# A change to a kernel

A Trainium2 kernel in raw Bass. Each change is traced through the code before it is run; then its result is given, and at the end why.

## The inputs

From the reference program:

~~~python
kernel_name = 'mk_decoder_postln_d2_seqx_r4_793a3d'
~~~

The reference program's inputs, by name, type and shape:

~~~text
x: float32 [16, 100, 256]
ctx_1024: float32 [16, 361, 256]
mask_BxS2_bf1: bool [16, 361]
L0_attn_Wq: float32 [256, 1024]
L0_attn_bq: float32 [1024]
L0_attn_Wk: float32 [256, 256]
L0_attn_bk: float32 [256]
L0_attn_Wv: float32 [256, 1024]
L0_attn_bv: float32 [1024]
L0_attn_sink_scalars: float32 [64, 1, 1]
L0_attn_v_nulls: float32 [64, 16]
L0_attn_Wo: float32 [256, 256]
L0_attn_bo: float32 [256]
L0_xattn_Wq: float32 [256, 256]
L0_xattn_bq: float32 [256]
L0_xattn_Wk: float32 [256, 256]
L0_xattn_bk: float32 [256]
L0_xattn_Wv: float32 [256, 256]
L0_xattn_bv: float32 [256]
L0_xattn_Wo: float32 [256, 256]
L0_xattn_bo: float32 [256]
L0_ffn_base_W: float32 [256, 256]
L0_ffn_base_b: float32 [256]
L0_ffn_disc_mu: float32 [8, 256]
L0_ffn_disc_sigma: float32 [8, 256]
L0_ffn_down_W: float32 [8, 256, 64]
L0_ffn_down_b: float32 [8, 64]
L0_ffn_up_W: float32 [8, 64, 256]
L0_ffn_up_b: float32 [8, 256]
L0_ffn_conv_W: float32 [8, 256, 256]
L0_ffn_conv_b: float32 [8, 256]
L1_attn_Wq: float32 [256, 256]
L1_attn_bq: float32 [256]
L1_attn_Wv: float32 [256, 256]
L1_attn_bv: float32 [256]
L1_attn_hyperplanes: float32 [17, 6]
L1_xattn_g_x: float32 [256]
L1_xattn_b_x: float32 [256]
L1_xattn_g_l: float32 [256]
L1_xattn_b_l: float32 [256]
L1_xattn_Wq: float32 [256, 1024]
L1_xattn_Wkv: float32 [256, 2048]
L1_xattn_Wout: float32 [1024, 256]
L1_xattn_g_o: float32 [256]
L1_xattn_b_o: float32 [256]
L1_ffn_Wr: float32 [256, 8]
L1_ffn_br: float32 [8]
L1_ffn_W1: float32 [8, 256, 1024]
L1_ffn_W2: float32 [8, 1024, 256]
~~~

## The kernel

This version passes the check below. Parts that the changes do not touch are left out, as marked.

~~~python
from contextlib import ExitStack
import concourse.bass as bass
import numpy as np
from concourse import mybir
F32 = mybir.dt.float32
U32 = mybir.dt.uint32
U8 = mybir.dt.uint8
BF16 = mybir.dt.bfloat16
ALU = mybir.AluOpType
ACT = mybir.ActivationFunctionType
AX = mybir.AxisListType.X
P = 128
NB, T, D = 16, 100, 256
KD = D // P
# ... lines 15 to 18 left out
SC = 361
EPS = 1e-5
# ... lines 21 to 23 left out
        self.eng, self.sem, self.per = eng, sem, per
    def start(self, i):
        self.base, self.n = i * self.per, 0
    def after(self, ins):
        ins.then_inc(self.sem, 1)
        self.n += 1
        self.eng.wait_ge(self.sem, self.base + self.n)
# ... lines 31 to 43 left out
    def sb(self, name, shape, dt=F32):
        return self.ctx.enter_context(self.nc.sbuf_tensor(f"{self.name}_{name}", shape, dt))
    def ps(self, name, shape):
        return self.ctx.enter_context(self.nc.psum_tensor(f"{self.name}_{name}", shape, F32))
    def sem(self, name):
        self.sems.append(self.nc.alloc_semaphore(f"{self.name}_{name}"))
        return self.sems[-1]
# ... lines 51 to 53 left out
    def want(self, name, shape, src, dt=F32):
        t = self.st.ctx.enter_context(self.st.nc.sbuf_tensor(f"{self.name}_{name}", shape, dt))
        self.pairs.append((t, src))
        return t
# ... lines 58 to 62 left out
    def wait(self, eng):
        eng.wait_ge(self.s_in, 16 * len(self.pairs))
# ... lines 65 to 79 left out
        first, last = isinstance(i, int) and i == 0, isinstance(i, int) and i == NB - 1
# ... lines 81 to 91 left out
        base = NB * len(self.fronts) + (NB - 1) * len(self.backs)
# ... lines 93 to 101 left out
        last = max(self.all.index(s) for s in self.fronts)
# ... lines 103 to 106 left out
def above(eng, sem, n):
    if not isinstance(n, int) or n > 0:
        eng.wait_ge(sem, n)
def over_batches(eng, body, apart=1):
# ... lines 111 to 116 left out
def parts(o):
    return [not isinstance(o, int) or 0 <= o + n < NB for n in (3, 2, 1, 0)]
# ... lines 119 to 126 left out
def self_attention(nc, X, ident, d, later):
# ... lines 128 to 130 left out
    with st:
        sb, ps, sem = st.sb, st.ps, st.sem
# ... lines 133 to 141 left out
        xs = sb("xs", [T, D])
        xT = sb("xT", [P, KD, T])
# ... lines 144 to 160 left out
        stats, mv, rs = sb("stats", [T, 6]), sb("mv", [T, 2]), sb("rs", [T, 2])
        eps = sb("eps", [T, 1])
        gap = sb("gap", [T, 1])
        pS = ps("pS", [P, 4, 512])
        pq = ps("pq", [P, 2, 512])
# ... lines 166 to 168 left out
        s_xs, s_xTp, s_xT = sem("xs_staged"), sem("xT_in_psum"), sem("xT_ready")
# ... lines 170 to 179 left out
        s_cTp, s_cT, s_y, s_yr = sem("ctxT_in_psum"), sem("ctxT_ready"), sem("y_in_psum"), sem("y_read")
        s_mv, s_rs, s_x = sem("ln_stats"), sem("ln_rstd"), sem("x_done")
        s_xb = sem("x_plus_bias")
# ... lines 183 to 186 left out
        with nc.Block() as block:
# ... lines 188 to 202 left out
                def x_turned(f):
                    pe.wait_ge(s_xs, f + 1)
                    above(pe, s_kT, f)
                    for k in range(KD):
                        last = nc.tensor.transpose(pk[:, k * T:(k + 1) * T], xs[:, k * P:(k + 1) * P],
                                                   ident[0:T, 0:T])
                    last.then_inc(s_xTp, 1)
# ... lines 210 to 345 left out
            def _(dv):
# ... lines 347 to 353 left out
                def k_roped(f):
# ... lines 355 to 362 left out
                    A = [ka[:, n].rearrange("p (h c) -> p h c", h=NH) for n in range(4)]
# ... lines 364 to 443 left out
                def normed(o):
                    dv.wait_ge(s_rs, o + 1)
                    nc.vector.tensor_scalar(X[0:T, o, :], y[:], mv[:, 0:1], rs[:, 1:2], ALU.subtract, ALU.mult)\
                        .then_inc(s_x, 1)
# ... lines 448 to 543 left out
                def rstd(o):
                    ac.wait_ge(s_mv, o + 1)
                    above(ac, s_x, o)
                    nc.scalar.activation(rs[:, 0:1], mv[:, 1:2], ACT.Ln, bias=eps[:, 0:1]).then_inc(s_a3, 1)
                    ac.wait_ge(s_a3, o + 1)
                    nc.scalar.activation(rs[:, 1:2], rs[:, 0:1], ACT.Exp, scale=-0.5).then_inc(s_rs, 1)
# ... lines 550 to 600 left out
            def _(po):
# ... lines 602 to 604 left out
                def q_roped(f):
# ... lines 606 to 611 left out
                    A = qa[:, :].rearrange("p (h c) -> p h c", c=DH // 2)
# ... lines 613 to 627 left out
                def body(o, par):
                    F, S, V, O = parts(o)
                    if O:
                        residual(o)
                    if F:
                        staged(o + 3)
                        q_roped(o + 3)
# ... lines 635 to 644 left out
def cross_attention(nc, X, ident, d, w, later):
# ... lines 646 to 654 left out
    NP = 4
    st = Stage(nc, "ca")
    with st:
        sb, ps, sem = st.sb, st.ps, st.sem
# ... lines 659 to 661 left out
        xs, xT = sb("xs", [T, D]), sb("xT", [P, KD, T])
# ... lines 663 to 674 left out
        stats, mv, rs, eps = sb("stats", [T, 6]), sb("mv", [T, 2]), sb("rs", [T, 2]), sb("eps", [T, 1])
        gap = sb("gap", [T, 1])
# ... lines 677 to 682 left out
        s_xs, s_qm = sem("xs_staged"), sem("q_masked")
        s_F, s_R = sem("side_filled"), sem("side_read")
# ... lines 685 to 687 left out
        s_xb, s_y, s_mv, s_ln, s_rs, s_x = (sem(n) for n in ("x_plus_bias", "y_ready", "ln_stats", "ln_log",
                                                             "ln_rstd", "x_done"))
        s_dv = sem("dve_chain")
        side = Side(SLOTS, s_F, s_R)
        with nc.Block() as block:
# ... lines 693 to 818 left out
            def _(dv):
                ch = Chain(dv, s_dv, 0)
                SET = 5
                def step(name, n, i, b):
# ... lines 823 to 830 left out
                    elif name in ("fv0", "fv1"):
                        dv.wait_ge(s_F, n + 1)
                        for c in ((0, 1) if name == "fv0" else (2,)):
                            ins = nc.vector.tensor_tensor(
# ... lines 835 to 838 left out
                    elif name == "bo":
# ... lines 840 to 843 left out
                        for q in range(2):
                            ins = nc.vector.tensor_tensor(
# ... lines 846 to 859 left out
                def normed(i):
                    dv.wait_ge(s_rs, i + 1)
                    nc.vector.tensor_scalar(X[0:T, i, :], y[:], mv[:, 0:1], rs[:, 1:2], ALU.subtract, ALU.mult)\
                        .then_inc(s_x, 1)
# ... lines 864 to 908 left out
            def _(ac):
                def step(name, n, i, b):
                    if name in ("fx", "bp"):
                        ac.wait_ge(s_F, n + 1)
                        dst = xT if name == "fx" else oT
                        nc.scalar.copy(dst[:, :, :].rearrange("p k t -> p (k t)"), pf[:, 0:KD * T]).then_inc(s_R, 1)
                    elif name in ("fc0", "fc1"):
                        ac.wait_ge(s_F, n + 1)
                        nc.scalar.copy(cT[:, int(name[-1]), :], pf[:, 0:SC]).then_inc(s_R, 1)
                    elif name in ("fk0", "fk1"):
                        e = int(name[-1])
                        ac.wait_ge(s_F, n + 1)
                        nc.scalar.activation(kT[b][:, e, :], pf[:, 0:SC], ACT.Identity, bias=bk[:, e:e + 1])\
                            .then_inc(s_R, 1)
                def rstd(i):
                    ac.wait_ge(s_mv, i + 1)
                    nc.scalar.activation(rs[:, 0:1], mv[:, 1:2], ACT.Ln, bias=eps[:, 0:1]).then_inc(s_ln, 1)
                    ac.wait_ge(s_ln, i + 1)
                    nc.scalar.activation(rs[:, 1:2], rs[:, 0:1], ACT.Exp, scale=-0.5).then_inc(s_rs, 1)
                def exps(i, m):
# ... lines 929 to 931 left out
                    for e in range(2):
                        ins = nc.scalar.activation(pr[m % NP][:, e, 0:SC], pS[0:T, 2 * (m % 2) + e, 0:SC], ACT.Exp,
                                                   bias=nm[m % 2][:, e:e + 1])
                    ins.then_inc(s_P, 1)
                def evac(n, quad, m):
                    ac.wait_ge(s_PTp, n + 1)
                    above(ac, s_AV, quad - 1)
                    nc.scalar.copy(pT[m % 4][:], pPT[:, :, 0:NC * T]).then_inc(s_PT, 1)
                def sums(i):
                    ac.wait_ge(s_AV, i * MQ + MQ)
                    nc.scalar.copy(avT[:, :, :].rearrange("p q t -> p (q t)"), pav[:, 0:4 * T]).then_inc(s_av, 1)
# ... lines 943 to 959 left out
                w.wait(ac)
# ... lines 961 to 971 left out
            def _(po):
                def stage(i):
                    if not isinstance(i, int) or i:
                        po.wait_ge(s_R, side.read_of(i - 1, "fx"))
                    nc.gpsimd.tensor_copy(xs[:], X[0:T, i, :]).then_inc(s_xs, 1)
                def residual(i, b):
                    nc.gpsimd.tensor_tensor(xb[b][:], X[0:T, i, :], bo[:], ALU.add).then_inc(s_xb, 1)
                def q_masked(i, b):
# ... lines 980 to 982 left out
                    for e in range(KD):
                        ins = nc.gpsimd.tensor_tensor(
                            qTm[b][:, e, :, :], qb[:, e, :].unsqueeze(1).broadcast_to([P, 2, T]),
                            odd[:, :].unsqueeze(2).broadcast_to([P, 2, T]), ALU.mult)
                    ins.then_inc(s_qm, 1)
# ... lines 988 to 993 left out
                w.wait(po)
                po.wait_ge(s_od, 1)
                q_masked(0, 0)
                ahead(1, 1)
                residual(0, 0)
                ahead(2, 0)
                residual(1, 1)
                ahead(3, 1)
                residual(2, 0)
                with po.Fori(0, (NB - 4) // 2) as j:
                    ahead(2 * j + 4, 0)
                    residual(2 * j + 3, 1)
                    ahead(2 * j + 5, 1)
                    residual(2 * j + 4, 0)
                po.wait_ge(s_x, NB - 2)
                residual(NB - 1, 1)
def adapter_operands(st, d):
# ... lines 1011 to 1017 stand in the diff
    w.wd = w.want("wd", [P, E, KD, R], d["L0_ffn_down_W"].rearrange("e (k p) n -> p e k n", p=P))
    w.wu = w.want("wu", [P, E, D], d["L0_ffn_up_W"].rearrange("e r n -> r e n"))
    w.bd = w.want("bd", [T, E, R], bcast(flat("L0_ffn_down_b"), T))
    w.bu = w.want("bu", [T, E, D], bcast(flat("L0_ffn_up_b"), T))
    w.bc = w.want("bc", [T, E, D], bcast(flat("L0_ffn_conv_b"), T))
# ... lines 1023 to 1029 stand in the diff
        wbT, wcT, wd, wu = w.wbT, w.wcT, w.wd, w.wu
        bd, bu, bc, bb = w.bd, w.bu, w.bc, w.bb
        sel, mu, sg = w.sel, w.mu, w.sg
# ... lines 1033 to 1060 stand in the diff
                sp.wait_ge(s_ix, 1)
                with nc.allow_non_contiguous_dma("16 indices to one row"):
                    sp.dma_start(ixr[:], ix[:, 0:1]).then_inc(s_ixr, 16)
                sp.wait_ge(s_ixr, 16)
            @block.tensor
# ... lines 1066 to 1087 stand in the diff
                n = 0
                for j, lhs in ((0, 1), (1, 0), (2, None)):
                    for k in range(KD):
                        a = ones[:, :] if lhs is None else momT[:, lhs * KD + k, :]
                        last = nc.tensor.matmul(pl[0:NB, 256:256 + E], a, tabT[:, j * KD + k, :],
# ... lines 1093 to 1248 stand in the diff
    w.wqT, w.wvT = (w.want(f"{n}T", [P, KD, D], rows(d[f"t_L1_attn_{n}"])) for n in ("Wq", "Wv"))
    w.bq, w.bv = w.want("bq", [P, KD], cols(d["L1_attn_bq"])), w.want("bv", [T, D], bcast(d["L1_attn_bv"], T))
    w.hmask = w.want("hmask", [P, HG], d["c_hmask"])
    w.hyp = w.want("hyp", [P, HG * NHP], d["t_hyperplanes"])
    w.hb = w.want("hb", [T, NHP], d["L1_attn_hyperplanes"][DH:DH + 1, :].broadcast_to([T, NHP]))
    w.pw = w.want("pw", [T, NH * NHP], d["c_pow2"])
    return w
def bucket_attention(nc, X, ident, d, w):
    NQ, HQ, NHP = 4, 4, 6
    NBK = 2 ** NHP
    SCALE = D ** -0.5
    SLOTS = [["fx"], ["fq"], ["fh"], ["fv", "bo"]]
    st = Stage(nc, "ba")
    with st:
        sb, ps, sem = st.sb, st.ps, st.sem
        wqT, wvT, bq, bv = w.wqT, w.wvT, w.bq, w.bv
        hmask, hyp, hb, pw = w.hmask, w.hyp, w.hb, w.pw
        xs, xT = sb("xs", [T, D]), sb("xT", [P, KD, T])
# ... lines 1267 to 1271 left out
        ones = sb("ones", [T, P], BF16)
        same = sb("same", [T, HQ, T])
        A = [sb(f"A{b}", [T, HQ, T]) for b in range(NQ)]
# ... lines 1275 to 1279 left out
        stats, mv, rs, eps = sb("stats", [T, 6]), sb("mv", [T, 2]), sb("rs", [T, 2]), sb("eps", [T, 1])
        gap = sb("gap", [T, 1])
# ... lines 1282 to 1286 left out
        s_xs, s_F, s_R = sem("xs_staged"), sem("side_filled"), sem("side_read")
# ... lines 1288 to 1290 left out
        s_mv, s_ln, s_rs, s_x = (sem(n) for n in ("ln_stats", "ln_log", "ln_rstd", "x_done"))
        s_dv, s_dq, s_df, s_pl = sem("setup_chain"), sem("quad_chain"), sem("step_chain"), sem("pool_chain")
        side = Side(SLOTS, s_F, s_R)
        with nc.Block() as block:
            @block.tensor
            def _(pe):
                def step(name, n, i, b):
                    if name == "fx":
                        pe.wait_ge(s_xs, i + 1)
# ... lines 1300 to 1323 left out
                    last.then_inc(s_F, 1)
# ... lines 1325 to 1381 left out
            def _(dv):
                SET = 5
                def step(name, n, i, b):
                    if name == "fq":
                        dv.wait_ge(s_F, n + 1)
                        for e in range(KD):
                            ins = nc.vector.tensor_scalar(qT[b][:, e, :], pf[:, e * T:(e + 1) * T], bq[:, e:e + 1],
# ... lines 1389 to 1420 left out
                def normed(i):
                    dv.wait_ge(s_rs, i + 1)
                    nc.vector.tensor_scalar(X[0:T, i, :], y[:], mv[:, 0:1], rs[:, 1:2], ALU.subtract, ALU.mult)\
                        .then_inc(s_x, 1)
# ... lines 1425 to 1470 left out
            def _(ac):
# ... lines 1472 to 1475 left out
                def rstd(i):
                    ac.wait_ge(s_mv, i + 1)
                    nc.scalar.activation(rs[:, 0:1], mv[:, 1:2], ACT.Ln, bias=eps[:, 0:1]).then_inc(s_ln, 1)
                    ac.wait_ge(s_ln, i + 1)
                    nc.scalar.activation(rs[:, 1:2], rs[:, 0:1], ACT.Exp, scale=-0.5).then_inc(s_rs, 1)
                def exps(i, m):
# ... lines 1482 to 1484 left out
                    for e in range(HQ):
                        ins = nc.scalar.activation(pr[m][:, e, :], A[m][:, e, :], ACT.Exp, bias=mx[m][:, e:e + 1])
# ... lines 1487 to 1491 left out
                def sums(i):
                    ac.wait_ge(s_AV, i * NQ + NQ)
                    nc.scalar.copy(avT[:, :, :].rearrange("p q t -> p (q t)"), pav[:, 0:NQ * T]).then_inc(s_av, 1)
# ... lines 1495 to 1559 left out
def latent_attention(nc, X, ident, d, w):
    DX = 64
    NE = NH * DX // P
    NC, SK = 4, SC + T
# ... lines 1564 to 1572 left out
        sb, ps, sem = st.sb, st.ps, st.sem
# ... lines 1574 to 1577 left out
        xs, cn = sb("xs", [T, D]), sb("cn", [P, 3, D])
# ... lines 1579 to 1587 left out
        xb, y0, y1, y2, y3 = (sb(n, [T, D]) for n in ("xb", "y0", "y1", "y2", "y3"))
        cst, cmv, crs = sb("cst", [P, 4, 6]), sb("cmv", [P, 4, 2]), sb("crs", [P, 2, 4])
        stats, mv, rs, eps = sb("stats", [T, 6]), sb("mv", [T, 2]), sb("rs", [T, 2]), sb("eps", [P, 1])
        gap = sb("gap", [T, 1])
# ... lines 1592 to 1596 left out
        s_xs, s_F, s_R = sem("xs_staged"), sem("side_filled"), sem("side_read")
# ... lines 1598 to 1601 left out
        s_xb, s_mv, s_ln, s_rs, s_x = (sem(n) for n in ("x_plus_bias", "ln_stats", "ln_log", "ln_rstd", "x_done"))
# ... lines 1603 to 1873 left out
                def rstd(i, r):
                    ac.wait_ge(s_mv, 2 * i + (r + 1))
                    nc.scalar.activation(rs[:, 0:1], mv[:, 1:2], ACT.Ln, bias=eps[0:T, 0:1]).then_inc(s_ln, 1)
                    ac.wait_ge(s_ln, 2 * i + (r + 1))
                    nc.scalar.activation(rs[:, 1:2], rs[:, 0:1], ACT.Exp, scale=-0.5).then_inc(s_rs, 1)
# ... lines 1879 to 1891 left out
                def sums(n, b, m):
                    ac.wait_ge(s_AV, n + 1)
                    nc.scalar.copy(oT[b][:, m, :], pav[:, m % 4, :]).then_inc(s_av, 1)
# ... lines 1895 to 1962 left out
    E = 8
# ... lines 1964 to 1968 left out
def routed_ffn(nc, X, ident, d, out, rows_in, rows_out, s_zero, w):
    E, F = 8, 1024
    KF = F // P
    st = Stage(nc, "rf")
    with st:
        sb, ps, sem = st.sb, st.ps, st.sem
# ... lines 1975 to 1982 left out
        with rt:
            wr, br, tri, ie, thr, blk = w.wr, w.br, w.tri, w.ie, w.thr, w.blk
            ones = rt.sb("ones", [T, T])
            xs, xT = rt.sb("xs", [T, D]), rt.sb("xT", [P, KD, T])
# ... lines 1987 to 1993 left out
            pt = rt.ps("pt", [P, 512])
            pl, pp = rt.ps("pl", [P, 512]), rt.ps("pp", [P, 512])
            s_xs, s_xTp, s_xT = rt.sem("xs_staged"), rt.sem("xT_in_psum"), rt.sem("xT_ready")
            s_l, s_lg, s_ex = rt.sem("logits_in_psum"), rt.sem("logits_ready"), rt.sem("exp_ready")
            s_oh, s_pp, s_ch = rt.sem("onehot_ready"), rt.sem("prefixes_in_psum"), rt.sem("dve_chain")
            with nc.Block() as block:
                @block.sync
                def _(sp):
                    for e in range(E):
                        sp.dma_start(w1[:, e], rows(d["L1_ffn_W1"][e])).then_inc(s_we[e], 16)
                        sp.dma_start(w2[:, e], rows(d["L1_ffn_W2"][e])).then_inc(s_we[e], 16)
# ... lines 2005 to 2024 left out
                def _(ac):
                    ac.wait_ge(s_lg, 1)
                    nc.scalar.activation(ex[:], lg[:], ACT.Exp, scale=-1.0).then_inc(s_ex, 1)
                    ac.wait_ge(s_ex, 1)
                @block.vector
                def _(dv):
# ... lines 2031 to 2061 left out
                    for s in (1, 2, 4, 8):
# ... lines 2063 to 2065 left out
                        src, n = dst, n + 1
# ... lines 2067 to 2069 left out
                    for s in (1, 2, 4):
                        dst = be[n % 2]
# ... lines 2072 to 2089 left out
                def _(po):
                    po.wait_ge(s_rt, 1)
                    po.wait_ge(s_zero, 16 * NBK)
                    for b in range(NB):
                        po.indirect_dma_start(rows_in[:, :], bass.IndirectOffsetOnAxis(ap=slot[:, b:b + 1], axis=0),
                                              X[0:T, b, :], None).then_inc(s_sc, 16)
                    po.wait_ge(s_sc, 16 * NB)
        bk = Stage(nc, "rb")
        with bk:
            xr = [bk.sb(f"xr{l}", [P, D]) for l in range(2)]
            xT = [bk.sb(f"xT{l}", [P, KD, P]) for l in range(2)]
# ... lines 2101 to 2105 left out
            s_st = [bk.sem(f"block_stored{l}") for l in range(2)]
            s_xTp, s_xT, s_h, s_g = (bk.sem(n) for n in ("xT_in_psum", "xT_ready", "h_in_psum", "gelu_ready"))
            s_gp, s_gT, s_y, s_yr = (bk.sem(n) for n in ("gT_in_psum", "gT_ready", "y_in_psum", "y_ready"))
            with nc.Block() as block:
# ... lines 2110 to 2123 left out
                def _(po):
                    def body(k, l, n):
                        above(po, s_xTp, k - 1)
                        po.dma_start(xr[l][:], rows_in[bass.ds(k * P, P), :]).then_inc(s_xr[l], 16)
                    for k in range(2):
                        body(k, k, 0)
                    with po.Fori(1, NBK // 2) as j:
                        body(2 * j, 0, j)
                        body(2 * j + 1, 1, j)
                @block.tensor
                def _(pe):
# ... lines 2135 to 2140 left out
                    def up(k, l, e):
# ... lines 2142 to 2156 left out
                    def down(k, e):
                        pe.wait_ge(s_gT, k + 1)
                        above(pe, s_yr, k)
                        for f in range(KF):
                            last = nc.tensor.matmul(py[:, 0:D], gT[:, f, :], w2[:, e, f, :],
                                                    start=f == 0, stop=f == KF - 1)
                        last.then_inc(s_y, 1)
                    def expert(k):
                        return pe.value_load(ebu[0:1, bass.ds(k, 1)], min_val=0, max_val=E - 1)
# ... lines 2166 to 2184 left out
                def _(ac):
                    def body(k):
                        ac.wait_ge(s_h, k + 1)
                        above(ac, s_gp, k)
                        nc.scalar.activation(g[:], ph[:, :, :].rearrange("p n c -> p (n c)"), ACT.Gelu).then_inc(s_g, 1)
                    body(0)
                    with ac.Fori(1, NBK) as k:
                        body(k)
# ... lines 2193 to 2223 left out
        with fn:
            y = fn.sb("y", [T, NB, D])
            st6, mv, rs, eps = fn.sb("st6", [T, NB, 6]), fn.sb("mv", [T, NB, 2]), fn.sb("rs", [T, 2, NB]), fn.sb("eps", [T, 1])
            s_ga, s_z, s_sm, s_mv = fn.sem("rows_gathered"), fn.sem("sums_ready"), fn.sem("stats_ready"), fn.sem("means_ready")
            s_ln, s_rs, s_x, s_out = fn.sem("log_ready"), fn.sem("rstd_ready"), fn.sem("x_done"), fn.sem("out_stored")
            s_gb = [fn.sem(f"gathered{b}") for b in range(4)]
            with nc.Block() as block:
                @block.gpsimd
                def _(po):
                    for b in range(NB):
                        po.indirect_dma_start(y[:, b, :], None, rows_out[:, :],
                                              bass.IndirectOffsetOnAxis(ap=slot[:, b:b + 1], axis=0))\
                            .then_inc(s_gb[b // 4], 16)
                @block.vector
                def _(dv):
                    nc.vector.memset(eps[:], EPS).then_inc(s_z, 1)
                    for b in range(NB):
                        if b % 4 == 0:
                            dv.wait_ge(s_gb[b // 4], 64)
                        nc.vector.scalar_tensor_tensor(out=X[0:T, b, :], in0=y[:, b, :], scalar=gate[:, b:b + 1],
                                                       in1=X[0:T, b, :], op0=ALU.mult, op1=ALU.add).then_inc(s_sm, 1)
                        if b:
                            dv.wait_ge(s_sm, b)
                            nc.vector.bn_stats(st6[:, b - 1, :], X[0:T, b - 1, :]).then_inc(s_mv, 1)
                    dv.wait_ge(s_sm, NB)
                    nc.vector.bn_stats(st6[:, NB - 1, :], X[0:T, NB - 1, :]).then_inc(s_mv, 1)
                    dv.wait_ge(s_mv, NB)
                    for b in range(NB):
                        nc.vector.bn_aggr(mv[:, b, :], st6[:, b, :]).then_inc(s_mv, 1)
                    dv.wait_ge(s_rs, 1)
                    for b in range(NB):
                        nc.vector.tensor_scalar(X[0:T, b, :], X[0:T, b, :], mv[:, b, 0:1], rs[:, 1, b:b + 1],
                                                ALU.subtract, ALU.mult).then_inc(s_x, 1)
                @block.scalar
                def _(ac):
                    ac.wait_ge(s_z, 1)
                    ac.wait_ge(s_mv, 2 * NB)
                    nc.scalar.activation(rs[:, 0, :], mv[:, :, 1], ACT.Ln, bias=eps[:, 0:1]).then_inc(s_ln, 1)
                    ac.wait_ge(s_ln, 1)
                    nc.scalar.activation(rs[:, 1, :], rs[:, 0, :], ACT.Exp, scale=-0.5).then_inc(s_rs, 1)
                @block.sync
                def _(sp):
                    o = out.rearrange("b t d -> t b d")
                    for b in range(0, NB, 4):
                        sp.wait_ge(s_x, b + 4)
                        sp.dma_start(o[:, b:b + 4, :], X[0:T, b:b + 4, :]).then_inc(s_out, 16)
                    sp.wait_ge(s_out, 16 * (NB // 4))
def build(nc, d, out):
# ... lines 2272 to 2274 left out
    with st:
        X = st.sb("X", [P, NB, D])
        ident, zero = st.sb("ident", [P, P]), st.sb("zero", [P, D])
        s_in = st.sem("x_loaded")
        s_z, s_zero = st.sem("zero_ready"), st.sem("rows_zeroed")
        with nc.Block() as block:
            @block.vector
            def _(dv):
                nc.vector.memset(zero[:], 0.0).then_inc(s_z, 1)
            @block.sync
            def _(sp):
                sp.dma_start(ident[:], d["c_ident"]).then_inc(s_in, 16)
                sp.dma_start(X[0:T, :, :], d["x"].rearrange("b t d -> t b d")).then_inc(s_in, 16)
                sp.wait_ge(s_z, 1)
                for k in range(NBK):
                    sp.dma_start(rows_in[k * P:(k + 1) * P, :], zero[:]).then_inc(s_zero, 16)
                sp.wait_ge(s_in, 32)
        route_in = router_operands(st, d)
        near = Stage(nc, "near")
        with near:
# ... lines 2295 to 2297 left out
            with far:
                latent_in = latent_operands(far, d)
                with mid:
                    adapter_in, bucket_in = adapter_operands(mid, d), bucket_operands(mid, d)
                    cross_attention(nc, X, ident, d, cross_in, (adapter_in, bucket_in, latent_in))
                    expert_adapter(nc, X, ident, d, adapter_in)
                    bucket_attention(nc, X, ident, d, bucket_in)
                latent_attention(nc, X, ident, d, latent_in)
        routed_ffn(nc, X, ident, d, out, rows_in, rows_out, s_zero, route_in)
def shape_constants():
    f = np.float32
    inv = (f(1.0) / (f(10000.0) ** (np.arange(0, DH, 2, dtype=f) / f(DH)))).astype(f)
    fr = (np.arange(T, dtype=f)[:, None] * inv[None, :]).astype(f)
    s, t = np.arange(T)[:, None], np.arange(T)[None, :]
    return {
        "c_cos": np.cos(fr).astype(f), "c_sin": np.sin(fr).astype(f),
# ... lines 2314 to 2320 stand in the diff
        "c_blocks": np.broadcast_to(np.arange(NBK, dtype=f)[None, :, None], (1, NBK, 8)).copy(),
        "c_ident": np.eye(P, dtype=f),
    }
def turned_weights(w):
    t = {f"t_{n}": np.swapaxes(np.asarray(w[n]), -1, -2)
         for n in ("L0_xattn_Wq", "L0_xattn_Wk", "L0_xattn_Wv", "L0_xattn_Wo", "L0_ffn_conv_W", "L0_ffn_base_W",
                   "L1_attn_Wq", "L1_attn_Wv")}
    h = np.asarray(w["L1_attn_hyperplanes"])
    t["t_hyperplanes"] = np.zeros((P, HG * h.shape[1]), h.dtype)
    for g in range(HG):
        t["t_hyperplanes"][g * DH:(g + 1) * DH, g * h.shape[1]:(g + 1) * h.shape[1]] = h[0:DH]
    return t
def kernel(**inputs):
    import concourse.bacc as bacc
    from concourse.bass_utils import run_bass_kernel_spmd
    nc = bacc.Bacc("TRN2", target_bir_lowering=False, num_devices=1)
# ... lines 2337 to 2347 left out
~~~

## The check

Each version is built for the chip and then run in the instruction-level simulator with its race detector on. The run must end, and the outputs must be finite and agree with the reference within bounds. A version can fail by a data race, a semaphore race, a deadlock, NaN or inf, wrong values, a read of memory that it has not written, or a refusal by the build. The simulator fills memory that was never written with NaN and refuses most reads of bytes that still belong to an earlier tile.

## Change 1, to the kernel above

~~~diff
--- before.py
+++ after.py
@@ -1011,7 +1011,7 @@
     E, R = 8, 64
     flat = lambda n: d[n].rearrange("e r -> (e r)")
     w = Operands(st, "ea")
-    w.sel = w.want("sel", [T, NB, NB], d["c_sel"])
+    w.sel = w.want("sel", [T, 4, 32], d["c_sel"])
     w.mu, w.sg = w.want("mu", [E, D], d["L0_ffn_disc_mu"]), w.want("sg", [E, D], d["L0_ffn_disc_sigma"])
     w.wcT = w.want("wcT", [P, E, KD, D], d["t_L0_ffn_conv_W"].rearrange("e (k p) n -> p e k n", p=P))
     w.wbT = w.want("wbT", [P, KD, D], rows(d["t_L0_ffn_base_W"]))
@@ -1023,7 +1023,8 @@
     w.bb = w.want("bb", [T, D], bcast(d["L0_ffn_base_b"], T))
     return w
 def expert_adapter(nc, X, ident, d, w):
-    E, R = 8, 64
+    E, R, NL = 8, 64, 4
+    NQ = NB // NL
     st = Stage(nc, "ea")
     with st:
         sb, ps, sem = st.sb, st.ps, st.sem
@@ -1033,28 +1034,22 @@
         xsq = sb("xsq", [T, NB, D])
         tab = sb("tab", [E, 3, D])
         tabT = sb("tabT", [P, 3 * KD, E])
-        mom, momT = sb("mom", [NB, 2 * D]), sb("momT", [P, 2 * KD, NB])
+        mom, momT = sb("mom", [P, 2 * D]), sb("momT", [P, 2 * KD, NB])
         ones = sb("ones", [P, NB])
         nl, top = sb("nl", [NB, E]), sb("top", [NB, E])
         ix, ixr = sb("ix", [NB, E], U32), sb("ixr", [1, NB], U32)
-        xs = [sb(f"xs{l}", [T, D]) for l in range(2)]
-        xT = [sb(f"xT{l}", [P, KD, T]) for l in range(2)]
-        hn = [sb(f"hn{l}", [T, P]) for l in range(2)]
-        hT = [sb(f"hT{l}", [P, T]) for l in range(2)]
-        an = [sb(f"an{l}", [T, D]) for l in range(2)]
-        aT = [sb(f"aT{l}", [P, KD, T]) for l in range(2)]
-        y0 = [sb(f"y0{l}", [T, D]) for l in range(2)]
-        y = [sb(f"y{l}", [T, D]) for l in range(2)]
-        stats = [sb(f"stats{l}", [T, 6]) for l in range(2)]
-        mv = [sb(f"mv{l}", [T, 2]) for l in range(2)]
-        rs = [sb(f"rs{l}", [T, 2]) for l in range(2)]
+        xT, aT = ([sb(f"{n}{l}", [P, KD, T]) for l in range(NL)] for n in ("xT", "aT"))
+        hn, hT = [sb(f"hn{l}", [T, P]) for l in range(NL)], [sb(f"hT{l}", [P, T]) for l in range(NL)]
+        an, xc, y = ([sb(f"{n}{l}", [T, D]) for l in range(NL)] for n in ("an", "xc", "y"))
+        stats, mv, rs = ([sb(f"{n}{l}", [T, m]) for l in range(NL)] for n, m in (("stats", 6), ("mv", 2), ("rs", 2)))
         eps = sb("eps", [T, 1])
         gap = sb("gap", [T, 1])
-        pt = [ps(f"pt{l}", [P, 512]) for l in range(2)]
-        pm, pl = ps("pm", [P, 512]), ps("pl", [P, 512])
+        pt, pc = [ps(f"pt{l}", [P, 512]) for l in range(NL)], [ps(f"pc{l}", [P, 512]) for l in range(NL)]
+        pm, pl, pq = pc[0], pc[1], pc[2]
         s_sq, s_tab, s_tabT, s_tabTr = sem("squares_ready"), sem("tables_ready"), sem("tablesT_in_psum"), sem("tablesT_read")
         s_m, s_mr, s_mT, s_mTr = sem("moments_in_psum"), sem("moments_read"), sem("momentsT_in_psum"), sem("momentsT_read")
         s_l, s_ix, s_ixr, s_dv = sem("losses_in_psum"), sem("indices_ready"), sem("indices_in_a_row"), sem("setup_chain")
+        s_bc = sem("biases_summed")
         with nc.Block() as block:
             @block.sync
             def _(sp):
@@ -1066,22 +1061,23 @@
             def _(pe):
                 w.wait(pe)
                 for part, src in ((0, X), (1, xsq)):
-                    if part:
-                        pe.wait_ge(s_sq, 1)
-                    for b in range(NB):
-                        last = nc.tensor.matmul(pm[0:NB, part * D:(part + 1) * D], sel[:, b, :], src[0:T, b, :],
-                                                start=b == 0, stop=b == NB - 1)
+                    for q in range(NQ):
+                        if part and q % 2 == 0:
+                            pe.wait_ge(s_sq, q // 2 + 1)
+                        for j in range(4):
+                            last = nc.tensor.matmul(pm[32 * j:32 * j + 32, part * D:(part + 1) * D], sel[:, q, :],
+                                                    src[0:T, 4 * q + j, :], start=q == 0, stop=q == NQ - 1)
+                    if not part:
+                        pe.wait_ge(s_tab, 1)
+                        for j in range(3):
+                            for k in range(KD):
+                                turned = nc.tensor.transpose(pl[:, (j * KD + k) * E:(j * KD + k + 1) * E],
+                                                             tab[:, j, k * P:(k + 1) * P], ident[0:E, 0:E])
+                        turned.then_inc(s_tabT, 1)
                 last.then_inc(s_m, 1)
-                pe.wait_ge(s_tab, 1)
-                for j in range(3):
-                    for k in range(KD):
-                        last = nc.tensor.transpose(pl[:, (j * KD + k) * E:(j * KD + k + 1) * E],
-                                                   tab[:, j, k * P:(k + 1) * P], ident[0:E, 0:E])
-                last.then_inc(s_tabT, 1)
                 pe.wait_ge(s_mr, 1)
                 for k in range(2 * KD):
-                    last = nc.tensor.transpose(pm[:, k * NB:(k + 1) * NB], mom[:, k * P:(k + 1) * P],
-                                               ident[0:NB, 0:NB])
+                    last = nc.tensor.transpose(pq[:, k * P:(k + 1) * P], mom[:, k * P:(k + 1) * P], ident[:, :])
                 last.then_inc(s_mT, 1)
                 pe.wait_ge(s_mTr, 1)
                 pe.wait_ge(s_tabTr, 1)
@@ -1093,156 +1089,200 @@
                                                 start=n == 0, stop=n == 3 * KD - 1)
                         n += 1
                 last.then_inc(s_l, 1)
+            @block.gpsimd
+            def _(po):
+                w.wait(po)
+                for l in range(NL):
+                    nc.gpsimd.memset(hn[l][:, R:P], 0.0)
+                nc.gpsimd.tensor_tensor(bc[:], bc[:], bb[:, :].unsqueeze(1).broadcast_to([T, E, D]), ALU.add)\
+                    .then_inc(s_bc, 1)
+                po.wait_ge(s_bc, 1)
             @block.vector
             def _(dv):
                 ch = Chain(dv, s_dv, 0)
                 ch.base, ch.n = 0, 0
-                nc.vector.tensor_tensor(xsq[:], X[0:T, :, :], X[0:T, :, :], ALU.mult).then_inc(s_sq, 1)
-                nc.vector.memset(eps[:], EPS)
-                nc.vector.memset(ones[:], 1.0)
-                for l in range(2):
-                    nc.vector.memset(hn[l][:, R:P], 0.0)
                 w.wait(dv)
                 ch.after(nc.vector.tensor_tensor(sg[:], sg[:], sg[:], ALU.mult))
                 ch.after(nc.vector.reciprocal(tab[:, 0, :], sg[:]))
                 ch.after(nc.vector.tensor_tensor(sg[:], mu[:], tab[:, 0, :], ALU.mult))
                 ch.after(nc.vector.tensor_scalar(tab[:, 1, :], sg[:], -2.0, None, ALU.mult))
+                nc.vector.memset(eps[:], EPS)
+                nc.vector.memset(ones[:], 1.0)
                 nc.vector.tensor_tensor(tab[:, 2, :], mu[:], sg[:], ALU.mult).then_inc(s_tab, 1)
-                dv.wait_ge(s_m, 1)
-                nc.vector.tensor_scalar(mom[:], pm[0:NB, :], 1.0 / T, None, ALU.mult).then_inc(s_mr, 1)
+                h = NB // 2
+                for q in range(2):
+                    nc.vector.tensor_tensor(xsq[:, q * h:(q + 1) * h, :], X[0:T, q * h:(q + 1) * h, :],
+                                            X[0:T, q * h:(q + 1) * h, :], ALU.mult).then_inc(s_sq, 1)
                 dv.wait_ge(s_tabT, 1)
                 nc.vector.tensor_copy(tabT[:, :, :].rearrange("p j e -> p (j e)"), pl[:, 0:3 * KD * E])\
                     .then_inc(s_tabTr, 1)
+                dv.wait_ge(s_m, 1)
+                nc.vector.tensor_scalar(mom[:], pm[:, :], 1.0 / T, None, ALU.mult).then_inc(s_mr, 1)
                 dv.wait_ge(s_mT, 1)
-                nc.vector.tensor_copy(momT[:, :, :].rearrange("p j e -> p (j e)"), pm[:, 0:2 * KD * NB])\
-                    .then_inc(s_mTr, 1)
-                ch.after(nc.vector.tensor_tensor(bc[:], bc[:], bb[:, :].unsqueeze(1).broadcast_to([T, E, D]), ALU.add))
+                for k in range(2 * KD):
+                    ins = nc.vector.tensor_copy(
+                        momT[:, k, :].rearrange("p (q j) -> p q j", j=4),
+                        pq[:, k * P:(k + 1) * P].rearrange("p (j q) -> p q j", j=4)[:, 0:NQ, :])
+                ins.then_inc(s_mTr, 1)
                 dv.wait_ge(s_l, 1)
                 ch.after(nc.vector.tensor_scalar(nl[:], pl[0:NB, 256:256 + E], -1.0, None, ALU.mult))
                 ch.after(nc.vector.max(top[:], nl[:]))
                 nc.vector.max_index(ix[:], top[:], nl[:]).then_inc(s_ix, 1)
                 dv.wait_ge(s_ix, 1)
-        pc = [ps(f"pc{l}", [P, 512]) for l in range(2)]
-        def over_pairs(eng, body):
-            body(-1)
-            with eng.Fori(0, NB // 2 - 1) as t:
-                body(t)
-            body(NB // 2 - 1)
-        def parts(t):
-            return [not isinstance(t, int) or t < NB // 2 - 1, not isinstance(t, int) or t >= 0]
-        s_xs = [sem(f"xs_staged{l}") for l in range(2)]
-        s_F = [sem(f"step_filled{l}") for l in range(2)]
-        s_R = [sem(f"step_read{l}") for l in range(2)]
-        s_ch = [sem(f"ln_chain{l}") for l in range(2)]
-        s_mv, s_ln, s_rs, s_x = ([sem(f"{n}{l}") for l in range(2)] for n in ("ln_stats", "ln_log", "ln_rstd", "x_done"))
-        NS = 6
+        s_xp, s_xT, s_dp, s_hn = sem("xT_in_psum"), sem("xT_ready"), sem("down_in_psum"), sem("down_ready")
+        s_hp, s_hT, s_up, s_an = sem("hT_in_psum"), sem("hT_ready"), sem("up_in_psum"), sem("up_ready")
+        s_ap, s_aT, s_yp, s_y = sem("aT_in_psum"), sem("aT_ready"), sem("conv_in_psum"), sem("y_ready")
+        s_xc, s_st, s_mv, s_ln, s_rs, s_x = (sem(n) for n in ("x_plus_bias", "ln_sums", "ln_stats", "ln_log",
+                                                               "ln_rstd", "x_done"))
+        def expert(eng, n):
+            return eng.value_load(ixr[0:1, n:n + 1], min_val=0, max_val=E - 1)
         with nc.Block() as block:
             @block.gpsimd
             def _(po):
-                def body(t):
-                    if parts(t)[0]:
-                        for l in range(2):
-                            above(po, s_F[l], NS * t + 1)
-                            nc.gpsimd.tensor_copy(xs[l][:], X[0:T, 2 * t + (l + 2), :]).then_inc(s_xs[l], 1)
-                over_pairs(po, body)
+                for n in range(NB):
+                    above(po, s_y, n - NL + 1)
+                    nc.gpsimd.tensor_tensor(xc[n % NL][:], X[0:T, n, :], bc[:, expert(po, n), :], ALU.add)\
+                        .then_inc(s_xc, 1)
             @block.tensor
             def _(pe):
-                def body(t):
-                    if not parts(t)[0]:
-                        return
-                    e = [pe.value_load(ixr[0:1, bass.ds(2 * t + (l + 2), 1)], min_val=0, max_val=E - 1)
-                         for l in range(2)]
-                    for s in range(NS):
-                        for l in range(2):
-                            if s == 0:
-                                pe.wait_ge(s_xs[l], t + 2)
-                            above(pe, s_R[l], NS * t + (NS + s))
-                            if s == 0:
-                                for k in range(KD):
-                                    last = nc.tensor.transpose(pt[l][:, k * T:(k + 1) * T], xs[l][:, k * P:(k + 1) * P],
-                                                               ident[0:T, 0:T])
-                            elif s == 1:
-                                for k in range(KD):
-                                    last = nc.tensor.matmul(pt[l][0:T, 256:256 + R], xT[l][:, k, :], wd[:, e[l], k, :],
-                                                            start=k == 0, stop=k == KD - 1)
-                            elif s == 2:
-                                last = nc.tensor.transpose(pt[l][:, 384:384 + T], hn[l][:, :], ident[0:T, 0:T])
-                            elif s == 3:
-                                last = nc.tensor.matmul(pt[l][0:T, 0:D], hT[l][0:R, :], wu[0:R, e[l], :],
-                                                        start=True, stop=True)
-                            elif s == 4:
-                                for k in range(KD):
-                                    last = nc.tensor.transpose(pt[l][:, 256 + k * T:256 + (k + 1) * T],
-                                                               an[l][:, k * P:(k + 1) * P], ident[0:T, 0:T])
-                            else:
-                                for k in range(KD):
-                                    last = nc.tensor.matmul(pc[l][0:T, 0:D], aT[l][:, k, :], wcT[:, e[l], k, :],
-                                                            start=False, stop=k == KD - 1)
-                            last.then_inc(s_F[l], 1)
-                        if s in (1, 3):
-                            for k in range(KD):
-                                nc.tensor.matmul(pc[s // 2][0:T, 0:D], xT[s // 2][:, k, :], wbT[:, k, :],
-                                                 start=k == 0, stop=False)
-                over_pairs(pe, body)
+                def x_turned(n):
+                    for k in range(KD):
+                        last = nc.tensor.transpose(pt[n % NL][:, k * T:(k + 1) * T], X[0:T, n, k * P:(k + 1) * P],
+                                                   ident[0:T, 0:T])
+                    last.then_inc(s_xp, 1)
+                def down(n, e):
+                    pe.wait_ge(s_xT, n + 1)
+                    for k in range(KD):
+                        last = nc.tensor.matmul(pt[n % NL][0:T, 256:256 + R], xT[n % NL][:, k, :], wd[:, e, k, :],
+                                                start=k == 0, stop=k == KD - 1)
+                    last.then_inc(s_dp, 1)
+                def h_turned(n):
+                    pe.wait_ge(s_hn, n + 1)
+                    nc.tensor.transpose(pt[n % NL][:, 384:384 + T], hn[n % NL][:, :], ident[0:T, 0:T]).then_inc(s_hp, 1)
+                def base(n):
+                    o = n // NL % 2 * D
+                    for k in range(KD):
+                        nc.tensor.matmul(pc[n % NL][0:T, o:o + D], xT[n % NL][:, k, :], wbT[:, k, :],
+                                         start=k == 0, stop=False)
+                def up(n, e):
+                    pe.wait_ge(s_hT, n + 1)
+                    nc.tensor.matmul(pt[n % NL][0:T, 0:D], hT[n % NL][0:R, :], wu[0:R, e, :], start=True, stop=True)\
+                        .then_inc(s_up, 1)
+                def a_turned(n):
+                    pe.wait_ge(s_an, n + 1)
+                    for k in range(KD):
+                        last = nc.tensor.transpose(pt[n % NL][:, 256 + k * T:256 + (k + 1) * T],
+                                                   an[n % NL][:, k * P:(k + 1) * P], ident[0:T, 0:T])
+                    last.then_inc(s_ap, 1)
+                def conv(n, e):
+                    o = n // NL % 2 * D
+                    pe.wait_ge(s_aT, n + 1)
+                    for k in range(KD):
+                        last = nc.tensor.matmul(pc[n % NL][0:T, o:o + D], aT[n % NL][:, k, :], wcT[:, e, k, :],
+                                                start=False, stop=k == KD - 1)
+                    last.then_inc(s_yp, 1)
+                for l in range(NL):
+                    x_turned(l)
+                for q in range(NQ):
+                    lanes = range(q * NL, (q + 1) * NL)
+                    e = [expert(pe, n) for n in lanes]
+                    for n in lanes:
+                        down(n, e[n % NL])
+                    for n in lanes:
+                        h_turned(n)
+                        above(pe, s_y, n - 2 * NL + 1)
+                        base(n)
+                    for n in lanes:
+                        up(n, e[n % NL])
+                    for n in lanes:
+                        a_turned(n)
+                    for n in lanes:
+                        if n + NL < NB:
+                            x_turned(n + NL)
+                    for n in lanes:
+                        conv(n, e[n % NL])
             @block.scalar
             def _(ac):
-                def body(t):
-                    front, tail = parts(t)
-                    for s in (0, 2, 4):
-                        for l in range(2):
-                            if not front:
-                                continue
-                            ac.wait_ge(s_F[l], NS * t + (NS + s + 1))
-                            if s == 2:
-                                nc.scalar.activation(hT[l][0:R, :], pt[l][0:R, 384:384 + T], ACT.Relu)\
-                                    .then_inc(s_R[l], 1)
-                            else:
-                                o, dst = (0, xT[l]) if s == 0 else (256, aT[l])
-                                nc.scalar.copy(dst[:, :, :].rearrange("p k t -> p (k t)"),
-                                               pt[l][:, o:o + KD * T]).then_inc(s_R[l], 1)
-                        for l in range(2):
-                            if s == 0 and tail:
-                                ac.wait_ge(s_mv[l], t + 1)
-                                nc.scalar.activation(rs[l][:, 0:1], mv[l][:, 1:2], ACT.Ln, bias=eps[:, 0:1])\
-                                    .then_inc(s_ln[l], 1)
-                                ac.wait_ge(s_ln[l], t + 1)
-                                nc.scalar.activation(rs[l][:, 1:2], rs[l][:, 0:1], ACT.Exp, scale=-0.5)\
-                                    .then_inc(s_rs[l], 1)
+                def x_read(n):
+                    ac.wait_ge(s_xp, n + 1)
+                    nc.scalar.copy(xT[n % NL][:, :, :].rearrange("p k t -> p (k t)"), pt[n % NL][:, 0:KD * T])\
+                        .then_inc(s_xT, 1)
+                def h_read(n):
+                    ac.wait_ge(s_hp, n + 1)
+                    nc.scalar.activation(hT[n % NL][0:R, :], pt[n % NL][0:R, 384:384 + T], ACT.Relu).then_inc(s_hT, 1)
+                def a_read(n):
+                    ac.wait_ge(s_ap, n + 1)
+                    nc.scalar.copy(aT[n % NL][:, :, :].rearrange("p k t -> p (k t)"), pt[n % NL][:, 256:256 + KD * T])\
+                        .then_inc(s_aT, 1)
+                def rstd(n):
+                    l = n % NL
+                    ac.wait_ge(s_mv, n + 1)
+                    nc.scalar.activation(rs[l][:, 0:1], mv[l][:, 1:2], ACT.Ln, bias=eps[:, 0:1]).then_inc(s_ln, 1)
+                    ac.wait_ge(s_ln, n + 1)
+                    nc.scalar.activation(rs[l][:, 1:2], rs[l][:, 0:1], ACT.Exp, scale=-0.5).then_inc(s_rs, 1)
                 nc.scalar.preload_act_table_set("natural_log_exp_and_others")
-                over_pairs(ac, body)
+                for l in range(NL):
+                    x_read(l)
+                for q in range(NQ):
+                    lanes = range(q * NL, (q + 1) * NL)
+                    for n in lanes:
+                        h_read(n)
+                    for n in lanes:
+                        if q:
+                            rstd(n - NL)
+                    for n in lanes:
+                        a_read(n)
+                    for n in lanes:
+                        if n + NL < NB:
+                            x_read(n + NL)
+                for n in range(NB - NL, NB):
+                    rstd(n)
             @block.vector
             def _(dv):
-                def body(t):
-                    front, tail = parts(t)
-                    if front:
-                        e = [dv.value_load(ixr[0:1, bass.ds(2 * t + (l + 2), 1)], min_val=0, max_val=E - 1)
-                             for l in range(2)]
-                        for l in range(2):
-                            dv.wait_ge(s_F[l], NS * t + (NS + 2))
-                            nc.vector.tensor_tensor(hn[l][:, 0:R], pt[l][0:T, 256:256 + R], bd[:, e[l], :], ALU.add)\
-                                .then_inc(s_R[l], 1)
-                    if tail:
-                        for l in range(2):
-                            dv.wait_ge(s_rs[l], t + 1)
-                            nc.vector.tensor_scalar(X[0:T, 2 * t + l, :], y[l][:], mv[l][:, 0:1], rs[l][:, 1:2],
-                                                    ALU.subtract, ALU.mult).then_inc(s_x[l], 1)
-                    if not front:
-                        return
-                    for l in range(2):
-                        dv.wait_ge(s_F[l], NS * t + (NS + 4))
-                        nc.vector.tensor_tensor(an[l][:], pt[l][0:T, 0:D], bu[:, e[l], :], ALU.add).then_inc(s_R[l], 1)
-                    for l in range(2):
-                        dv.wait_ge(s_F[l], NS * t + (NS + 6))
-                        nc.vector.tensor_tensor(y0[l][:], pc[l][0:T, 0:D], bc[:, e[l], :], ALU.add).then_inc(s_R[l], 1)
-                        dv.wait_ge(s_R[l], NS * t + (NS + 6))
-                        nc.vector.tensor_tensor(y[l][:], y0[l][:], X[0:T, 2 * t + (l + 2), :], ALU.add)\
-                            .then_inc(s_ch[l], 1)
-                        dv.wait_ge(s_ch[l], 2 * t + 3)
-                        nc.vector.bn_stats(stats[l][:], y[l][:]).then_inc(s_ch[l], 1)
-                        dv.wait_ge(s_ch[l], 2 * t + 4)
-                        nc.vector.memset(gap[:], 0.0)
-                        nc.vector.bn_aggr(mv[l][:], stats[l][:]).then_inc(s_mv[l], 1)
-                over_pairs(dv, body)
+                def down_read(n, e):
+                    dv.wait_ge(s_dp, n + 1)
+                    nc.vector.tensor_tensor(hn[n % NL][:, 0:R], pt[n % NL][0:T, 256:256 + R], bd[:, e, :], ALU.add)\
+                        .then_inc(s_hn, 1)
+                def up_read(n, e):
+                    dv.wait_ge(s_up, n + 1)
+                    nc.vector.tensor_tensor(an[n % NL][:], pt[n % NL][0:T, 0:D], bu[:, e, :], ALU.add).then_inc(s_an, 1)
+                def conv_read(n):
+                    o = n // NL % 2 * D
+                    dv.wait_ge(s_yp, n + 1)
+                    dv.wait_ge(s_xc, n + 1)
+                    nc.vector.tensor_tensor(y[n % NL][:], pc[n % NL][0:T, o:o + D], xc[n % NL][:], ALU.add)\
+                        .then_inc(s_y, 1)
+                def sums(n):
+                    dv.wait_ge(s_y, n + 1)
+                    nc.vector.bn_stats(stats[n % NL][:], y[n % NL][:]).then_inc(s_st, 1)
+                def means(n):
+                    dv.wait_ge(s_st, n + 1)
+                    nc.vector.memset(gap[:], 0.0)
+                    nc.vector.bn_aggr(mv[n % NL][:], stats[n % NL][:]).then_inc(s_mv, 1)
+                def normed(n):
+                    dv.wait_ge(s_rs, n + 1)
+                    nc.vector.tensor_scalar(X[0:T, n, :], y[n % NL][:], mv[n % NL][:, 0:1], rs[n % NL][:, 1:2],
+                                            ALU.subtract, ALU.mult).then_inc(s_x, 1)
+                for q in range(NQ + 1):
+                    lanes = range(q * NL, (q + 1) * NL)
+                    if q < NQ:
+                        e = [expert(dv, n) for n in lanes]
+                        for n in lanes:
+                            down_read(n, e[n % NL])
+                    if q:
+                        for n in lanes:
+                            sums(n - NL)
+                        for n in lanes:
+                            means(n - NL)
+                    if q < NQ:
+                        for n in lanes:
+                            up_read(n, e[n % NL])
+                    if q:
+                        for n in lanes:
+                            normed(n - NL)
+                    if q < NQ:
+                        for n in lanes:
+                            conv_read(n)
 def bucket_operands(st, d):
     NHP = 6
     w = Operands(st, "ba")
@@ -2314,7 +2354,7 @@
         "c_causal": np.where(s <= t, 0.0, -BIG).astype(f),
         "c_hmask": (np.arange(P)[:, None] // DH == np.arange(HG)[None, :]).astype(f),
         "c_odd": (np.arange(P)[:, None] // DH % 2 == np.arange(2)[None, :]).astype(f),
-        "c_sel": np.broadcast_to(np.eye(NB, dtype=f), (T, NB, NB)).copy(),
+        "c_sel": np.broadcast_to(np.eye(4, 32, dtype=f), (T, 4, 32)).copy(),
         "c_pow2": np.tile((2.0 ** np.arange(6)).astype(f), (T, NH)),
         "c_tri": (s < t).astype(f), "c_experts": np.broadcast_to(np.arange(8, dtype=f), (T, NB, 8)).copy(),
         "c_thresholds": np.broadcast_to(P * np.arange(NTH, dtype=f), (T, 8, NTH)).copy(),
~~~

### Trace

1. The diff, in order.
 - `sel` goes from [T,NB,NB] to [T,4,32]. `NL = 4` and `NQ = 4` are added.
 - `mom` becomes [P,2D]. The lanes go from 2 to 4, `xs` and `y0` go, and `xc` comes.
 - PSUM becomes `pt` x4 and `pc` x4, with `pm, pl, pq = pc[0], pc[1], pc[2]`. `s_bc` is new.
 - PE setup: the moments go to four 32-partition groups, the table transposes move between the two parts, and the `mom` transposes go to `pq` with the full `ident`.
 - A Pool setup block clears `hn` and sums `bc` with `bb`.
 - DVE setup: `xsq` in two halves, `mom` over 128 partitions, and `momT` filled by four strided copies.
 - The main block is unrolled, with single semaphores (`s_xp` to `s_x`) in place of per-lane ones.
 - `c_sel` becomes `np.eye(4, 32)` broadcast.

2. Do the moment matmuls compute the right sums? `sel[:, q, :]` is [100,32] with ones in column q only. `src[0:T, 4 * q + j, :]` is [100,256]. For q=0, j=0, batch 0 lands on partition 0. For q=1, j=2, batch 6 lands on partition 65. For q=3, j=3, batch 15 lands on partition 99. Batch 4q+j sits at row 32j+q. The output starts are 0, 32, 64 and 96, which the Trainium skill's TensorE page gives as legal column tiles.

3. Do the interleaved starts destroy sums? Each `start=q == 0` covers one quadrant of bank `pc[0]`. The Trainium skill's PSUM page confines a clear to the bank and the quadrants written, so group j=1 leaves j=0 alone. Part 1 starts after part 0 has issued its last accumulation; it clears bits, not data. All 32 rows of each quadrant are written, zeros included, so `pm[:, :]` holds no NaN from unwritten bytes.

4. Setup semaphores. `xsq` halves post `s_sq` 1 and 2. PE waits for 1 at q=0, which needs batches 0 to 7, and for 2 at q=2, which needs batches 8 to 15. DVE posts `s_tab` before `xsq`, and PE waits for it between the parts; DVE then waits `s_tabT` after the `xsq` work. No cycle appears. `s_m` is on the last part-1 matmul, and DVE waits for 1 before reading `pm`.

5. The transpose of `mom`: input [128,128] per k, `ident[:, :]` is [128,128], output `pq[:, k * P:(k + 1) * P]`, k=0..3, 512 fp32 columns, exactly one bank. Column k·128+32j+q then holds batch 4q+j.

6. Do the copies into `momT` agree in shape? The destination is `momT[:, k, :].rearrange("p (q j) -> p q j", j=4)`: 16 columns, so [128,4,4] with dim 1 = q and dim 2 = j. The source is `pq[:, k * P:(k + 1) * P]`, rearranged with `j=4` and sliced `[:, 0:NQ, :]`. Its 128 columns with j=4 give q=32; taken in the order p, j, q, the view is [128,4,32]. In that order the slice `[:, 0:NQ, :]` applies to dim 1, which is j with extent 4, and 0:4 keeps all of it. The result in that order is [128,4,32], 128 elements per partition, against 16 in the destination. In that order this holds for k=0, 1, 2 and 3 alike, and nothing later in the expression narrows the last dim.

7. Could the mismatch be harmless? A `tensor_copy` is elementwise; in that order, 128 source elements have no place in 16 destination elements, and neither dim has extent 1 to broadcast. The shapes are static Python values, so in that order a shape check at build sees 4 by 32 against 4 by 4. If it were let through, 128 elements could not fill `momT[:, k, :]` correctly: either a write count that disagrees with the destination pattern, or a write past the 16 columns, or the first 16 source entries in j, q order (row 0..15 of quadrant 0, mostly zeros) and so wrong routing.

8. PSUM: 4 `pt` plus 4 `pc`, each 2 KiB, is 8 banks, the whole 16 KiB. It fits, provided that no other PSUM tensor is open; the three aliases add none.

9. SBUF: per lane now 800+800+512+400+3·1024+40 = 5624 bytes, four lanes 22496. Before, per lane 1024+800+512+400+1024+800+1024+1024+40 = 6648, two lanes 13296. Growth is about 9.2 KB, less 512 for `sel`. The total cannot be formed because the other declarations are left out.

10. `bc`: Pool adds `bb` in place and ends with `po.wait_ge(s_bc, 1)` before the Block closes; the readers of `bc` are in the next Block. `hn[l][:, R:P]` is cleared by Pool in the same earlier Block. Both are covered.

11. Main block reuse. `xc[0]` for n=4 is guarded by `above(po, s_y, 1)`, after `conv_read(0)`. `base(8)` writes half 0 of `pc[0]` after `s_y` >= 1. `x_read(4)` overwrites `xT[0]` after `a_read(0)`, which follows `base(0)` on PE. For n=15 the `s_y` threshold is 8, posted by `conv_read(7)`. In these, byte reuse closes.

12. Is one bank touched by two engines at once? `x_turned(4)` writes `pt[0]` columns 0 to 199 while `a_read(0)` may read columns 256 to 455; PE waits for no `s_aT` between `a_turned` and `x_turned`. `base(4)` writes `pc[0]` half 1 while DVE may still be reading half 0 for n=0. The columns are disjoint, the bank and quadrants are the same. The Trainium skill's PSUM page says such pairs collide, so this is a possible second fault, dependent on timing and met only when the program runs.

13. Weighing. The bank overlap of step 12 depends on the schedule. If the order of step 6 holds, its operand mismatch is certain and comes when the instruction is constructed, before anything runs. The forecast is that the build stops at the `tensor_copy` from `pq` into `momT`, with [128,4,32] against [128,4,4].

Verdict before the run: the build refuses it (chance of passing: 4 in 100).

### Result

The version failed with a data race.

~~~text
PsumBankConflict: PSUM bank conflict (core 0): PE WRITE(ea_pt0) and the earlier Activation READ(ea_pt0) both use PSUM bank 0, partitions 0-31, and nothing orders them: the earlier instruction is Activation instruction #890 and engine PE is only synchronized with Activation instructions through #889.
Prior Instruction I-5651 : ACT TensorCopy wait:S[ea_aT_in_psum]>=1 out=[dt.float32@ea_aT0_set:[[200, 128], [1, 200]]] in=[dt.float32@ea_pt0_set+256:[[512, 128], [1, 200]]]  update:S[ea_aT_ready]++1
Current Instruction I-4891 :  PE Matmult out=[dt.float32@ea_pt0_set:[[512, 128], [1, 100]]] in=[dt.float32@io_ident_set:[[128, 100], [1, 100]], dt.float32@io_X_set+1024:[[4096, 100], [1, 128]]] start_tensor_calc=True stop_tensor_calc=True is_transpose=True tile_size=(128, 128) tile_position=(0, 0) 
~~~

## Why change 1 failed

Another version passed the same check. Against the failing version (the hunks that bear on the fault; 4 others are left out):

~~~diff
--- before.py
+++ after.py
@@ -1190,17 +1188,16 @@
                         down(n, e[n % NL])
                     for n in lanes:
                         h_turned(n)
-                        above(pe, s_y, n - 2 * NL + 1)
+                        above(pe, s_y, n - NL + 1)
                         base(n)
                     for n in lanes:
                         up(n, e[n % NL])
                     for n in lanes:
                         a_turned(n)
                     for n in lanes:
+                        conv(n, e[n % NL])
                         if n + NL < NB:
                             x_turned(n + NL)
-                    for n in lanes:
-                        conv(n, e[n % NL])
             @block.scalar
             def _(ac):
                 def x_read(n):
~~~

The message pairs `a_read(0)` with `x_turned(4)`. The activation copy waits for `S[ea_aT_in_psum]>=1` and reads `ea_pt0` from column 256. The PE transpose reads `io_X` at offset 1024 = 4·256, batch 4, and writes `ea_pt0` columns 0 to 99. PE issues `a_turned(0)` to `a_turned(3)` and then `x_turned(n + NL)`, which has no wait. PE's last wait on ScalarE's work was `pe.wait_ge(s_hT, n + 1)` in `up`, which reaches `h_read(3)`, likely #889. `a_read(0)` follows it as #890. The columns are disjoint but the bank and partitions are the same.

The rule is on the Trainium skill's PSUM page: two engines may not touch one bank and quadrant at once, whatever the columns. The message applies it.

The repair puts `conv(n, e[n % NL])` directly before `x_turned(n + NL)`. Its `pe.wait_ge(s_aT, n + 1)` then orders the read of each lane before the write. This is a cure. The kernel before the change was protected by `above(pe, s_R[l], NS * t + (NS + s))` before every step.

A chip would be harmed when the two accesses overlap: that page records an error status and wrong data in colliding reads. No chip run is shown.

The trace in hindsight. Step 12 found this very pair, and step 13 ranked it below step 6. Steps 7 and 13 drew a certain refusal from step 6's [128,4,32] view. The program built and ran into the second block, so that forecast was false: the printed line has `"p (j q) -> p q j"`, not the order p, j, q of step 6. With q before j the slice `0:NQ` narrows q from 32 to 4, and the source is [128,4,4], like the destination `"p (q j) -> p q j"`.

Step 12 also called the overlap a matter of timing, yet the check objects to a missing order, and no wait that covers `a_read(n)` stands between `a_turned(n)` and `x_turned(n + NL)` on any schedule.

Its second pair was false. `base(4)` follows `h_turned(4)`, whose `pe.wait_ge(s_hn, n + 1)` needs 5. `down_read(4)` posts that after `conv_read(0)` on VectorE, whose queue the skill gives as strict FIFO, so half 0 was already read. The passing version waits on `s_y` for `n - NL + 1`, so that pair is ordered there too. Step 11 checked bytes only, which was too narrow for PSUM.

To carry over. When a change reorders matmuls or transposes that share a PSUM bank across pipeline stages, find for each write the wait that covers the last read of that bank by another engine, even at disjoint columns.
